# A change to a kernel

A Trainium2 kernel in raw Bass. Each change is traced through the code before it is run; then its result is given, and at the end why.

## The inputs

From the reference program:

~~~python
kernel_name = 'mk_xattn_ffn_d1_seqx_r4_6466b8'
~~~

The reference program's inputs, by name, type and shape:

~~~text
x: float32 [16, 128, 512]
ctx_2048: float32 [16, 128, 512]
L0_xattn_Wq: float32 [512, 512]
L0_xattn_Wk: float32 [128, 512]
L0_xattn_Wv: float32 [128, 512]
L0_xattn_Wfc: float32 [512, 512]
L0_xattn_bfc: float32 [512]
L0_ffn_w_gating: float32 [2, 512, 2048]
L0_ffn_w_linear: float32 [2048, 512]
~~~

## The kernel

This version passes the check below. Parts that the changes do not touch are left out, as marked.

~~~python
from contextlib import ExitStack
import concourse.bass as bass
from concourse import mybir
F32 = mybir.dt.float32
F32R = mybir.dt.float32r
F16 = mybir.dt.float16
BF16 = mybir.dt.bfloat16
FP8 = mybir.dt.float8e4
ALU = mybir.AluOpType
ACT = mybir.ActivationFunctionType
AX_X = mybir.AxisListType.X
P = 128
D = 512
KT = D // P
BATCHES = 16
SEQ = 128
NB = 4
TOK = NB * SEQ
BLOCKS = BATCHES // NB
HEADS, GROUPS, HD = 32, 8, 16
HPG = HEADS // GROUPS
PAIRS = GROUPS // 2
HIDDEN = 2048
HT = HIDDEN // P
# ... lines 25 to 27 left out
TILES = NB * GROUPS
LAG = 3
PBUF = LAG + 1
VPARTS = 3
VW = VPARTS * HD + 1
UHEADS = 2 * HPG
USES = HEADS // UHEADS
CHUNK = 1024
MAX_ROWS = 4
SROWS = 96
W_KV, W_Q, W_FC, W_GATE, W_LIN = 0, 1, 3, 5, 5 + HT
CHUNKS = W_LIN + HT // 2
W_EARLY = 8
# ... lines 41 to 49 stand in the diff
        def sb(name, shape, dt):
            return ctx.enter_context(nc.sbuf_tensor(name, shape, dt))
        def shared(first, second):
            with ExitStack() as inner:
                a = [inner.enter_context(nc.sbuf_tensor(*s)) for s in first]
            b = [ctx.enter_context(nc.sbuf_tensor(*s)) for s in second]
            return a + b
        def sem(name):
            return ctx.enter_context(nc.semaphore(name))
        wk = sb("wk", [P, 2, KT, P], F32R)
        wv = sb("wv", [P, KT, 2, P], F32R)
        wq = sb("wq", [P, 2, KT, D], F32R)
        wfc = sb("wfc", [P, 2, KT, D], F32R)
        wgate8 = sb("wgate8", [P, HT, KT, 2, P], FP8)
        wlin8 = sb("wlin8", [P, HT, D], FP8)
        bias = sb("bias", [P, D], F32)
        ident = sb("ident", [P, P], F32)
        max_sel = sb("max_sel", [P, 2, P], F32)
        half_neg = sb("half_neg", [P, NB], F32)
        stage, act8 = shared([("stage", [P, 2, CHUNK], F32)], [("act8", [P, HT, TOK], FP8)])
        xin = sb("xin", [P, NB, D], F32)
        x1 = sb("x1", [P, NB, D], F32)
        xn2 = sb("xn2", [P, D], F32)
        cin = sb("cin", [P, KT, TOK], F32)
        cq = sb("cq", [P, 2, KT, TOK], F32R)
# ... lines 75 to 77 left out
        khl = sb("khl", [P, 2, TOK], F32R)
        xn, qs = shared([("xn", [P, 2, D], F32)], [("qs", [P, PAIRS, HPG, TOK], F32R)])
        ks = sb("ks", [P, PAIRS, 2, TOK], F32R)
        vt = sb("vt", [P, NB, GROUPS, VW], BF16)
        vhalf, vsum, vrest, gate, ff, prod = shared(
            [("vhalf", [P, NB, P], F32), ("vsum", [P, NB, P], F32), ("vrest", [P, NB, P], F32)],
# ... lines 84 to 90 stand in the diff
        aoT = sb("aoT", [P, 2, KT, P], F32R)
        x2T = sb("x2T", [P, KT, TOK], FP8)
        y = sb("y", [P, D], BF16)
        bn1 = sb("bn1", [P, NB, 6], F32)
        mv1 = sb("mv1", [P, NB, 2], F32)
        var1 = sb("var1", [P, NB], F32)
        rstd1 = sb("rstd1", [P, NB], F32)
        bn2 = sb("bn2", [P, 6], F32)
        mv2 = sb("mv2", [P, 2], F32)
        var2 = sb("var2", [P, 1], F32)
        rstd2 = sb("rstd2", [P, 1], F32)
        bank = [ctx.enter_context(nc.psum_tensor(f"bank{i}", [P, D], F32)) for i in range(8)]
        A, T, O, G = bank[0:2], bank[2:4], bank[4:6], bank[6:8]
        x_in = [sem(f"x_in{b}") for b in range(NB)]
        c_in = sem("c_in")
        w_in = [sem(f"w_in{i}") for i in range(2)]
        b_in = sem("b_in")
        k_stacked = sem("k_stacked")
        q_stacked = sem("q_stacked")
        m_stacked = sem("m_stacked")
        stored = [sem(f"stored{b}") for b in range(NB)]
        zeroed = sem("zeroed")
        filled = sem("filled")
        consts = sem("consts")
        w_hi = sem("w_hi")
        w_used = sem("w_used")
        sel_in = sem("sel_in")
        c_hi, c_lo = sem("c_hi"), sem("c_lo")
        stat1, mv1_ok, var1_ok, rstd1_ok, xn_ok = (
            sem("stat1"), sem("mv1_ok"), sem("var1_ok"), sem("rstd1_ok"), sem("xn_ok"))
        xT_done, xT_hi, xT_lo = sem("xT_done"), sem("xT_hi"), sem("xT_lo")
        k_done, k_hi, k_lo = sem("k_done"), sem("k_hi"), sem("k_lo")
        v_done, v_half, v_sum, v_hi, v_rest, v_mid, v_ok = (
            sem("v_done"), sem("v_half"), sem("v_sum"), sem("v_hi"), sem("v_rest"), sem("v_mid"), sem("v_ok"))
        q_done, q_hi, q_lo = sem("q_done"), sem("q_hi"), sem("q_lo")
        xb_ok = sem("xb_ok")
        s_done, max_ok, mhi_ok, mneg_ok, mT_done, mrow_ok = (
            sem("s_done"), sem("max_ok"), sem("mhi_ok"), sem("mneg_ok"), sem("mT_done"), sem("mrow_ok"))
        st_done, p32_ok, phi_ok, plo_ok = sem("st_done"), sem("p32_ok"), sem("phi_ok"), sem("plo_ok")
        pv_done, osum_ok, orec_ok, ao_ok = sem("pv_done"), sem("osum_ok"), sem("orec_ok"), sem("ao_ok")
        aoT_done, aoT_hi, aoT_lo, fc_done = sem("aoT_done"), sem("aoT_hi"), sem("aoT_lo"), sem("fc_done")
        x1_ok, stat2, mv2_ok, var2_ok, rstd2_ok, xn2_ok, x2T_done, x2T_ok = (
            sem("x1_ok"), sem("stat2"), sem("mv2_ok"), sem("var2_ok"), sem("rstd2_ok"), sem("xn2_ok"),
            sem("x2T_done"), sem("x2T_ok"))
        gate_done, ff_done, gate_ok, ff_ok, gelu_ok, prod_ok, act_ok = (
            sem("gate_done"), sem("ff_done"), sem("gate_ok"), sem("ff_ok"), sem("gelu_ok"), sem("prod_ok"),
            sem("act_ok"))
        lin_done, y_ok, out_ok = sem("lin_done"), sem("y_ok"), sem("out_ok")
        def tok(b):
            return slice(b * SEQ, (b + 1) * SEQ)
        def is_first(t):
            return isinstance(t, int) and t == 0
        block = ctx.enter_context(nc.Block())
        @block.sync
        def _(sp):
            def load_chunk(c):
                if c >= 2:
                    sp.wait_ge(w_used, c - 1)
                sp.dma_start(stage[:, c % 2, :], w_d[c]).then_inc(w_in[c % 2], 16)
            def stack_k(t):
                sp.wait_ge(k_lo, t + 1)
                if is_first(t):
                    sp.wait_ge(zeroed, 1)
                for pair in range(PAIRS):
                    for par in range(2):
                        for slot, part in enumerate((0, 0, 1)):
# ... lines 157 to 165 stand in the diff
                                     cq[32 * pair:32 * pair + 32, part, js, :].bitcast(F32)).then_inc(q_stacked, 16)
            def stack_max(t, i):
                sp.wait_ge(mrow_ok, NB * t + i + 1)
# ... lines 169 to 175 stand in the diff
            def next_input(t, i):
                sp.wait_ge(xb_ok, NB * t + i + 1)
# ... lines 178 to 207 stand in the diff
            for c in (W_Q + 1, W_FC, W_FC + 1):
                load_chunk(c)
            moves(0, False)
            with sp.Fori(1, BLOCKS - 1) as t:
                moves(t, False)
            moves(BLOCKS - 1, True)
            for i in range(NB):
                store(BLOCKS - 1, i)
            for i in range(NB):
                sp.wait_ge(stored[i], 16 * BLOCKS)
        @block.tensor
        def _(pe):
            def three(out, a, b, first, last):
                pe.matmul(out, a[1], b[0], start=first, stop=False)
                pe.matmul(out, a[0], b[1], start=False, stop=False)
                return pe.matmul(out, a[0], b[0], start=False, stop=last)
            def project_k(t):
                if is_first(t):
                    pe.wait_ge(w_used, W_KV + 1)
                else:
                    pe.wait_ge(phi_ok, TILES * t)
                for k in range(KT):
                    pe.wait_ge(c_lo, KT * t + k + 1)
                    mm = three(T[0][:, :], [wk[:, p, k, :] for p in range(2)], [cq[:, p, k, :] for p in range(2)],
                               k == 0, k == KT - 1)
                mm.then_inc(k_done, 1)
            def project_v(t):
                if not is_first(t):
                    pe.wait_ge(orec_ok, NB * USES * t)
                for b in range(NB):
                    out = O[b // 2][:, 2 * P * (b % 2):2 * P * (b % 2) + 2 * P]
                    for k in range(KT):
                        for part in (1, 0):
                            mm = pe.matmul(out, cq[:, part, k, tok(b)], wv[:, k, :, :].rearrange("p a n -> p (a n)"),
                                           start=k == 0 and part == 1, stop=k == KT - 1 and part == 0)
                    if b % 2:
                        mm.then_inc(v_done, 1)
            def turn_x(t, b):
                pe.wait_ge(xn_ok, NB * t + b + 1)
                if b == 0 and not is_first(t):
                    pe.wait_ge(mrow_ok, NB * t)
                if b >= 2:
                    pe.wait_ge(xT_lo, NB * t + b - 1)
                if is_first(t) and b == 0:
                    pe.wait_ge(consts, 1)
                for k in range(KT):
                    mm = pe.transpose(A[b % 2][:, k * P:(k + 1) * P], xn[:, b % 2, k * P:(k + 1) * P], ident[:, :])
                mm.then_inc(xT_done, 1)
            def project_q(t, j):
                if j == 0:
                    pe.wait_ge(xT_lo, NB * t + NB)
                    if is_first(t):
                        pe.wait_ge(w_used, W_Q + 2)
                if j >= 2:
                    pe.wait_ge(q_lo, HPG * t + j - 1)
                for k in range(KT):
                    mm = three(A[j % 2][:, :], [wq[:, p, k, j * P:(j + 1) * P] for p in range(2)],
                               [xT[:, p, k, :] for p in range(2)], k == 0, k == KT - 1)
                mm.then_inc(q_done, 1)
            def scores(t, i, s):
                pair, j0 = s // 2, 2 * (s % 2)
# ... lines 269 to 281 stand in the diff
                pe.wait_ge(mneg_ok, NB * t + i + 1)
                pe.transpose(A[0][:, 0:P], mneg[:, :].bitcast(F32), ident[:, :]).then_inc(mT_done, 1)
            def scores_t(t, n):
                i, g = divmod(n, GROUPS)
                if g == 0:
                    pe.wait_ge(m_stacked, 16 * MAX_ROWS * (NB * t + i + 1))
                    if is_first(t) and i == 0:
                        pe.wait_ge(sel_in, 1)
                if n >= 2:
                    pe.wait_ge(phi_ok, TILES * t + n - 1)
                pe.matmul(T[n % 2][:, :], ks[0:SROWS + MAX_ROWS, g // 2, g % 2, tok(i)],
                          qs[0:SROWS + MAX_ROWS, g // 2, :, tok(i)], start=True, stop=True).then_inc(st_done, 1)
            def weigh_values(t, n):
                i, g = divmod(n, GROUPS)
                m = n // 2
                pe.wait_ge(plo_ok, TILES * t + n + 1)
                if n == 0:
                    pe.wait_ge(v_ok, t + 1)
                if n % 2 == 0 and m >= 2:
                    pe.wait_ge(orec_ok, NB * USES * t + m - 1)
                for j in range(HPG):
                    c = (HPG * (n % 2) + j) * VW
                    out = O[m % 2][:, c:c + VW]
                    pe.matmul(out, plo[:, n % PBUF, tok(j)], vt[:, i, g, :], start=True, stop=False)
                    mm = pe.matmul(out, phi[:, n % PBUF, tok(j)], vt[:, i, g, :], start=False, stop=True)
                mm.then_inc(pv_done, 1)
            def turn_out(t, i):
                pe.wait_ge(ao_ok, USES * (NB * t + i + 1))
# ... lines 310 to 313 left out
                for k in range(KT):
                    mm = pe.transpose(G[1][:, k * P:(k + 1) * P], ao[:, k * P:(k + 1) * P], ident[:, :])
                mm.then_inc(aoT_done, 1)
            def project_out(t, i):
                pe.wait_ge(aoT_lo, NB * t + i + 1)
                if is_first(t) and i == 0:
                    pe.wait_ge(w_used, W_FC + 2)
                for k in range(KT):
                    mm = three(G[1][:, :], [aoT[:, p, k, :] for p in range(2)], [wfc[:, p, k, :] for p in range(2)],
                               k == 0, k == KT - 1)
                mm.then_inc(fc_done, 1)
            def turn_x2(t, i):
                pe.wait_ge(xn2_ok, NB * t + i + 1)
                for k in range(KT):
                    mm = pe.transpose(G[1][:, k * P:(k + 1) * P], xn2[:, k * P:(k + 1) * P], ident[:, :])
                mm.then_inc(x2T_done, 1)
            turn = pe.alloc_register("turn")
# ... lines 331 to 335 left out
            def up(f, u):
                count = in_register(HT * f + u if u else NB * (f + 1))
                pe.wait_ge(w_used, W_LIN)
                pe.wait_ge(gate_ok if u else x2T_ok, count)
                for k in range(KT):
                    mm = pe.matmul(G[0][:, :], wgate8[:, u, k, 0, :], x2T[:, k, :], start=k == 0, stop=k == KT - 1)
                mm.then_inc(gate_done, 1)
                if u:
                    pe.wait_ge(w_used, W_LIN)
                    pe.wait_ge(ff_ok, count)
                for k in range(KT):
                    mm = pe.matmul(G[1][:, :], wgate8[:, u, k, 1, :], x2T[:, k, :], start=k == 0, stop=k == KT - 1)
                mm.then_inc(ff_done, 1)
            def down(f, i, lo, hi):
                if lo == hi:
                    return
                if lo == 0:
                    count = in_register(NB * f + i if i else HT * (f + 1))
                    pe.wait_ge(w_used, CHUNKS)
                    pe.wait_ge(y_ok if i else act_ok, count)
                for h in range(lo, hi):
# ... lines 357 to 372 stand in the diff
                for j in range(1, HPG):
                    project_q(t, j)
# ... lines 375 to 408 stand in the diff
            turn_x2(f, NB - 1)
            for u in range(HT):
                up(f, u)
# ... lines 412 to 414 left out
        def _(act):
            def weight_hi(c, pairs):
                act.wait_ge(w_in[c % 2], 16 * (c // 2 + 1))
# ... lines 418 to 429 stand in the diff
                    act.copy(vhalf[:, 2 * h:2 * h + 2, :],
                             O[h][:, :].rearrange("p (b a n) -> p b a n", b=2, a=2)[:, :, 1, :]).then_inc(v_half, 1)
            def values_hi(t):
                act.wait_ge(v_sum, 2 * t + 2)
                act.copy(vt[:, :, :, 0:HD], vsum[:, :, :].rearrange("p b (g d) -> p b g d", g=GROUPS)).then_inc(v_hi, 1)
            def values_mid(t):
                act.wait_ge(v_rest, t + 1)
                act.copy(vt[:, :, :, HD:2 * HD],
# ... lines 438 to 443 stand in the diff
                if not is_first(t):
                    act.wait_ge(k_stacked, 16 * K_MOVES * t)
                act.copy(khl[:, 0, :], T[0][:, :]).then_inc(k_hi, 1)
            def queries_hi(t, j):
                act.wait_ge(q_done, HPG * t + j + 1)
# ... lines 449 to 455 stand in the diff
                    act.wait_ge(plo_ok, TILES * t + n - PBUF + 1)
                act.activation(p32[:, n % PBUF, :], T[n % 2][:, :], ACT.Exp, scale=QUARTER).then_inc(p32_ok, 1)
                if n >= PBUF:
                    act.wait_ge(pv_done, TILES * t + n - PBUF + 1)
                act.activation(phi[:, n % PBUF, :], T[n % 2][:, :], ACT.Exp, scale=QUARTER).then_inc(phi_ok, 1)
            def out_hi(t, i):
                act.wait_ge(aoT_done, NB * t + i + 1)
                act.copy(aoT[:, 0, :, :], G[1][:, :].rearrange("p (k n) -> p k n", k=KT)).then_inc(aoT_hi, 1)
            def x2_out(t, i):
                act.wait_ge(consts, 1)
                act.wait_ge(x2T_done, NB * t + i + 1)
                act.activation(x2T[:, :, tok(i)], G[1][:, :].rearrange("p (k n) -> p k n", k=KT), ACT.Copy,
                               saturate=False).then_inc(x2T_ok, 1)
            def up_out(f, u):
# ... lines 470 to 472 left out
                if u == 0:
                    act.wait_ge(v_ok, f + 2 if not (isinstance(f, int) and f == BLOCKS - 1) else BLOCKS)
                act.copy(gate[:, u % 2, :], G[0][:, :]).then_inc(gate_ok, 1)
                act.wait_ge(ff_done, HT * f + u + 1)
                act.copy(ff[:, u % 2, :], G[1][:, :]).then_inc(ff_ok, 1)
                act.wait_ge(gate_ok, HT * f + u + 1)
                act.activation(gate[:, u % 2, :], gate[:, u % 2, :], ACT.Gelu_apprx_tanh).then_inc(gelu_ok, 1)
            def down_out(f, i):
                act.wait_ge(lin_done, NB * f + i + 1)
# ... lines 482 to 540 stand in the diff
            for u in range(HT):
                up_out(f, u)
            for i in range(NB):
                down_out(f, i)
        @block.vector
        def _(dve):
            def low(dst, src, high):
                return dve.tensor_tensor(dst, src, high.bitcast(F32), ALU.subtract)
            def weight_lo(c, triples):
                dve.wait_ge(w_hi, c + 1)
                for dst, src, high in triples:
                    ins = low(dst, src, high)
                ins.then_inc(w_used, 1)
            def square_lo(c, w, h):
                rows = slice(2 * h, 2 * h + 2)
                weight_lo(c, [(w[:, 1, rows, :], stage[:, c % 2, :].rearrange("p (k n) -> p k n", k=2), w[:, 0, rows, :])])
            def weight_fp8(c):
# ... lines 558 to 563 left out
                dve.tensor_scalar(dst, stage[:, c % 2, :], FP8_MAX, -FP8_MAX, ALU.min, ALU.max,
                                  saturate=False).then_inc(w_used, 1)
            def chunk(c):
                if c < W_GATE:
# ... lines 568 to 590 stand in the diff
                dve.wait_ge(k_hi, t + 1)
                low(khl[:, 1, :], T[0][:, :], khl[:, 0, :]).then_inc(k_lo, 1)
            def values_sum(t):
                for h in range(2):
                    dve.wait_ge(v_half, 2 * t + h + 1)
                    dve.tensor_tensor(vsum[:, 2 * h:2 * h + 2, :],
                                      O[h][:, :].rearrange("p (b a n) -> p b a n", b=2, a=2)[:, :, 0, :],
                                      vhalf[:, 2 * h:2 * h + 2, :], ALU.add).then_inc(v_sum, 1)
            def xT_low(t, b):
                dve.wait_ge(xT_hi, NB * t + b + 1)
                low(xT[:, 1, :, tok(b)], A[b % 2][:, :].rearrange("p (k n) -> p k n", k=KT),
                    xT[:, 0, :, tok(b)]).then_inc(xT_lo, 1)
            def queries_lo(t, j):
                dve.wait_ge(q_hi, HPG * t + j + 1)
                low(cq[:, 1, j, :], A[j % 2][:, :], cq[:, 0, j, :]).then_inc(q_lo, 1)
            def maxima(t, i, s):
# ... lines 607 to 613 stand in the diff
                dve.wait_ge(max_ok, TILES * t + GROUPS * (i + 1))
                dve.tensor_scalar(mneg[:, 0:HEADS], flat, NEG, None, ALU.mult).then_inc(mhi_ok, 1)
# ... lines 616 to 630 stand in the diff
                dve.tensor_tensor(ao[:, u * P:(u + 1) * P].rearrange("p (h d) -> p h d", h=UHEADS),
                                  osum[:, b, :].rearrange("p (h d) -> p h d", h=UHEADS),
                                  orec[:, b, :].rearrange("p (h o) -> p h o", o=1).broadcast_to([P, UHEADS, HD]),
                                  ALU.mult).then_inc(ao_ok, 1)
            def out_lo(t, i):
                dve.wait_ge(aoT_hi, NB * t + i + 1)
                low(aoT[:, 1, :, :], G[1][:, :].rearrange("p (k n) -> p k n", k=KT), aoT[:, 0, :, :]).then_inc(aoT_lo, 1)
            def residual(t, i):
# ... lines 639 to 643 left out
                dve.wait_ge(consts, 1)
# ... lines 645 to 659 left out
                dve.wait_ge(prod_ok, HT * f + u + 1)
                dve.tensor_scalar(act8[:, u, :], prod[:, u % 2, :], FP8_MAX, -FP8_MAX, ALU.min, ALU.max,
                                  saturate=False).then_inc(act_ok, 1)
# ... lines 663 to 696 stand in the diff
                    for c in range(W_FC, W_EARLY):
                        chunk(c)
                for u in range(HT):
                    if not first:
# ... lines 701 to 724 stand in the diff
                        finish(t - 1, i - 1)
                    if g == 5 and 1 <= i < NB:
                        out_lo(t, i - 1)
                    if g == 7 and 1 <= i < NB:
# ... lines 729 to 740 stand in the diff
            norm2_apply(f, NB - 1)
            for u in range(HT):
                product(f, u)
# ... lines 744 to 749 left out
        def _(pool):
            def rstd(dst, var, n):
                return pool.tensor_tensor(dst, var, half_neg[:, 0:n], ALU.pow)
            def norm_rstd(t, b):
                pool.wait_ge(var1_ok, NB * t + b + 1)
                rstd(rstd1[:, b:b + 1], var1[:, b:b + 1], 1).then_inc(rstd1_ok, 1)
# ... lines 756 to 758 left out
            def values_parts(t):
                def part(n):
                    return vt[:, :, :, n * HD:(n + 1) * HD]
                rest = vrest[:, :, :].rearrange("p b (g d) -> p b g d", g=GROUPS)
                pool.wait_ge(v_hi, t + 1)
                pool.tensor_tensor(rest, vsum[:, :, :].rearrange("p b (g d) -> p b g d", g=GROUPS), part(0),
# ... lines 765 to 767 left out
            def weights_lo(t, n):
                pool.wait_ge(phi_ok, TILES * t + n + 1)
                pool.tensor_tensor(plo[:, n % PBUF, :], p32[:, n % PBUF, :], phi[:, n % PBUF, :],
                                   ALU.subtract).then_inc(plo_ok, 1)
            def add_bias(t, i):
                if is_first(t):
                    pool.wait_ge(x_in[i], 16)
# ... lines 775 to 787 stand in the diff
                    if n < TILES:
                        weights_lo(t, n)
                    if g == 5 and 1 <= i < NB:
# ... lines 791 to 796 stand in the diff
            pool.memset(mneg[:, :].bitcast(F32), 0.0)
            pool.memset(vt[:, :, :, VW - 1:VW], 1.0)
            pool.memset(half_neg[:, :], -0.5)
# ... lines 800 to 803 left out
            rows = max_sel[SROWS:P, :, :]
            pool.affine_select(out=rows, in_=rows, compare_op=ALU.not_equal, fill=1.0, base=0,
                               pattern=[[-1, 2], [0, P]], channel_multiplier=1).then_inc(filled, 1)
            pool.wait_ge(filled, 4)
            pool.affine_select(out=rows, in_=rows, compare_op=ALU.not_equal, fill=1.0, base=-2,
                               pattern=[[-1, 2], [0, P]], channel_multiplier=1).then_inc(consts, 1)
# ... lines 810 to 818 stand in the diff
    import concourse.bacc as bacc
    from concourse.bass_utils import run_bass_kernel_spmd
    def host(name):
        return np.asarray(inputs[name])
    x = host("x").reshape(BLOCKS, NB, SEQ, D)
    ctx = host("ctx_2048").reshape(BLOCKS, TOK, KT, P).transpose(0, 3, 2, 1)
    wk = host("L0_xattn_Wk").T.reshape(KT, P, P).transpose(1, 0, 2)
    wv = host("L0_xattn_Wv").T.reshape(KT, P, P).transpose(1, 0, 2)
    wq = host("L0_xattn_Wq").reshape(GROUPS, HPG, HD, KT, P).transpose(4, 3, 1, 0, 2)
    wfc = host("L0_xattn_Wfc").T.reshape(KT, P, D).transpose(1, 0, 2)
    gate = host("L0_ffn_w_gating").reshape(2, KT, P, HT, P).transpose(3, 2, 1, 0, 4)
    lin = host("L0_ffn_w_linear").reshape(HT // 2, 2, P, D).transpose(0, 2, 1, 3)
    w = np.concatenate([
        np.concatenate([wk.reshape(1, P, -1), wv.reshape(1, P, -1)], axis=2),
        wq.reshape(P, 2, CHUNK).transpose(1, 0, 2),
# ... lines 834 to 845 left out
~~~

## The check

Each version is built for the chip and then run in the instruction-level simulator with its race detector on. The run must end, and the outputs must be finite and agree with the reference within bounds. A version can fail by a data race, a semaphore race, a deadlock, NaN or inf, wrong values, a read of memory that it has not written, or a refusal by the build. The simulator fills memory that was never written with NaN and refuses most reads of bytes that still belong to an earlier tile. The race detector takes semaphore waits and drains, with what follows from them, as order. Queue order serves between TensorE's matmuls and transposes, except in the row-tile case below; on another engine it does not order a compute instruction's write after an earlier compute instruction's read, whatever the distance. It also counts as data races, when nothing orders them, two engines on one PSUM bank and 32-partition quadrant, reads included; two matmuls from different row tiles of one tiling mode into one bank and quadrant; and two Pool instructions in which different Q7 cores both read or both write the same 16 partitions, the cores being counted from each operand's start partition. A wait on an engine's compute instruction covers its earlier compute instructions. Most reads of SBUF or PSUM bytes last written under another tensor's name are refused, padding included.

## Change 1, to the kernel above

~~~diff
--- before.py
+++ after.py
@@ -41,9 +41,11 @@
 LIN_PIECES = [(0, 0), (0, 2), (2, 4), (4, 6), (6, 8), (8, 11), (11, 14), (14, 16)]
 SLOTS = TILES + LAG + 1
 K_MOVES = PAIRS * 2 * 3
-Q_MOVES = 2 * PAIRS * 3
-SCORES_AFTER = [5, 6, 7, 8]
-MAX_AFTER = 11
+Q_MOVES = PAIRS * 3
+SCORES_BESIDE = {3: [(0, 0), (0, 1)], 4: [(0, 2), (0, 3)], 5: [(0, 4), (0, 5)], 6: [(0, 6), (0, 7)],
+                 8: [(1, 0)], 9: [(1, 1)], 10: [(1, 2)], 11: [(1, 3)], 12: [(1, 4)], 13: [(1, 5)],
+                 14: [(1, 6)], 15: [(1, 7)]}
+MAX_BESIDE = 8
 def xattn_ffn_kernel(nc, x_d, ctx_d, w_d, bfc_d, out_d):
     ctx = ExitStack()
     with ctx:
@@ -84,7 +86,7 @@
             [("gate", [P, 2, TOK], BF16), ("ff", [P, 2, TOK], BF16), ("prod", [P, 2, TOK], BF16)])
         mx = sb("mx", [P, 2, PAIRS, HPG], F32)
         mneg = sb("mneg", [P, P], F32R)
-        mrow = sb("mrow", [64, P], F32R)
+        mrow = sb("mrow", [64, 2, P], F32R)
         osum = sb("osum", [P, 2, P], F32)
         orec = sb("orec", [P, 2, UHEADS], F32)
         ao = sb("ao", [P, D], F32)
@@ -157,9 +159,8 @@
                             src, dst = 32 * pair + HD * par, 32 * slot + HD * par
                             sp.dma_start(ks[dst:dst + HD, pair, par, :].bitcast(F32),
                                          khl[src:src + HD, part, :].bitcast(F32)).then_inc(k_stacked, 16)
-            def stack_q(t, half):
-                js = slice(2 * half, 2 * half + 2)
-                sp.wait_ge(q_lo, HPG * t + 2 * half + 2)
+            def stack_q(t, js):
+                sp.wait_ge(q_lo, HPG * t + js.stop)
                 for pair in range(PAIRS):
                     for slot, part in enumerate((0, 1, 0)):
                         sp.dma_start(qs[32 * slot:32 * slot + 32, pair, js, :].bitcast(F32),
@@ -169,7 +170,7 @@
                 n = PAIRS * HPG
                 for r in range(MAX_ROWS):
                     sp.dma_start(qs[SROWS + r:SROWS + r + 1, :, :, tok(i)].rearrange("o a j k -> o (a j) k").bitcast(F32),
-                                 mrow[r * n:(r + 1) * n, :].bitcast(F32)).then_inc(m_stacked, 16)
+                                 mrow[r * n:(r + 1) * n, i % 2, :].bitcast(F32)).then_inc(m_stacked, 16)
             def store(f, i):
                 sp.wait_ge(out_ok, NB * f + i + 1)
                 sp.dma_start(out_d[f, i], x1[:, i, :]).then_inc(stored[i], 16)
@@ -178,30 +179,39 @@
                 sp.dma_start(xin[:, i, :], x_d[t + 1, i]).then_inc(x_in[i], 16)
             def moves(t, last):
                 first = is_first(t)
+                if not last:
+                    sp.wait_ge(c_lo, KT * (t + 1))
+                    sp.dma_start(cin[:, :, :], ctx_d[t + 1]).then_inc(c_in, 16)
                 stack_k(t)
-                if not last:
-                    sp.dma_start(cin[:, :, :], ctx_d[t + 1]).then_inc(c_in, 16)
-                stack_q(t, 0)
-                stack_q(t, 1)
-                if first:
+                if first:
+                    stack_q(t, slice(0, HPG // 2))
+                    stack_q(t, slice(HPG // 2, HPG))
                     for c in range(W_FC + 2, W_EARLY):
                         load_chunk(c)
+                else:
+                    stack_q(t, slice(0, HPG))
                 stack_max(t, 0)
+                if not first:
+                    stack_max(t, 1)
                 for n in range(SLOTS):
                     i, g = divmod(n, GROUPS)
                     if first and W_EARLY + n < CHUNKS:
                         load_chunk(W_EARLY + n)
+                    if first and n == 2:
+                        stack_max(t, 1)
+                    if g == 2 and 1 <= i < NB - 1:
+                        stack_max(t, i + 1)
                     if g == 2 and i and not first:
                         store(t - 1, i - 1)
-                    if g == 6 and i + 1 < NB:
-                        stack_max(t, i + 1)
                     if g == 6 and i and not last:
                         next_input(t, i - 1)
                 if not last:
                     next_input(t, NB - 1)
+            for b in range(2):
+                sp.dma_start(xin[:, b, :], x_d[0, b]).then_inc(x_in[b], 16)
             load_chunk(W_KV)
             sp.dma_start(cin[:, :, :], ctx_d[0]).then_inc(c_in, 16)
-            for b in range(NB):
+            for b in range(2, NB):
                 sp.dma_start(xin[:, b, :], x_d[0, b]).then_inc(x_in[b], 16)
             load_chunk(W_Q)
             sp.dma_start(bias[:, :], bfc_d.partition_broadcast(P)).then_inc(b_in, 16)
@@ -269,13 +279,13 @@
                 n = GROUPS * i + s
                 if n == 0:
                     pe.wait_ge(k_stacked, 16 * K_MOVES * (t + 1))
-                    pe.wait_ge(q_stacked, 16 * Q_MOVES * (t + 1))
+                    pe.wait_ge(q_stacked, 16 * Q_MOVES * (t + 2))
                 if n >= 2:
                     pe.wait_ge(max_ok, TILES * t + n - 1)
-                if i and s == 0:
+                if i and s == 1:
                     pe.wait_ge(mrow_ok, NB * t + i)
                 for j in range(2):
-                    mm = pe.matmul(A[s % 2][:, 2 * SEQ * j:2 * SEQ * (j + 1)], qs[0:SROWS, pair, j0 + j, tok(i)],
+                    mm = pe.matmul(A[(s + 1) % 2][:, 2 * SEQ * j:2 * SEQ * (j + 1)], qs[0:SROWS, pair, j0 + j, tok(i)],
                                    ks[0:SROWS, pair, :, tok(i)], start=True, stop=True)
                 mm.then_inc(s_done, 1)
             def turn_max(t, i):
@@ -357,16 +367,19 @@
                     mm = pe.matmul(G[0][:, :], act8[:, h, tok(i)], wlin8[:, h, :], start=h == 0, stop=h == HT - 1)
                 if hi == HT:
                     mm.then_inc(lin_done, 1)
-            def step(t):
+            def step(t, last):
                 first = is_first(t)
+                if first:
+                    turn_x(t, 0)
+                    turn_x(t, 1)
                 project_k(t)
                 if not first:
                     turn_out(t - 1, NB - 1)
                 project_v(t)
+                turn_x(t, 2)
                 if not first:
                     project_out(t - 1, NB - 1)
-                for b in range(NB):
-                    turn_x(t, b)
+                turn_x(t, 3)
                 project_q(t, 0)
                 if not first:
                     turn_x2(t - 1, NB - 1)
@@ -375,34 +388,36 @@
                 for u in range(HT):
                     if not first:
                         up(t - 1, u)
-                    if u in SCORES_AFTER:
-                        s = 2 * SCORES_AFTER.index(u)
-                        scores(t, 0, s)
-                        scores(t, 0, s + 1)
-                    if u == MAX_AFTER:
+                    if u == MAX_BESIDE:
                         turn_max(t, 0)
+                    for i, s in SCORES_BESIDE.get(u, []):
+                        scores(t, i, s)
                 for n in range(SLOTS):
                     i, g = divmod(n, GROUPS)
-                    if g < 4 and i + 1 < NB:
-                        scores(t, i + 1, 2 * g)
-                        scores(t, i + 1, 2 * g + 1)
+                    if g == 0 and i + 1 < NB:
+                        turn_max(t, i + 1)
+                    if i + 2 < NB:
+                        scores(t, i + 2, g)
                     if n < TILES:
                         scores_t(t, n)
                     if not first and n < TILES:
                         down(t - 1, i, *LIN_PIECES[g])
                     if 0 <= n - LAG < TILES:
                         weigh_values(t, n - LAG)
-                    if g == 5 and i + 1 < NB:
-                        turn_max(t, i + 1)
                     if g == 4 and 1 <= i < NB:
                         turn_out(t, i - 1)
                     if g == 6 and 1 <= i < NB:
                         project_out(t, i - 1)
                     if g == 1 and i >= 2:
                         turn_x2(t, i - 2)
-            step(0)
-            with pe.Fori(1, BLOCKS) as t:
-                step(t)
+                    if n == TILES + 2 and not last:
+                        turn_x(t + 1, 0)
+                if not last:
+                    turn_x(t + 1, 1)
+            step(0, False)
+            with pe.Fori(1, BLOCKS - 1) as t:
+                step(t, False)
+            step(BLOCKS - 1, True)
             f = BLOCKS - 1
             turn_out(f, NB - 1)
             project_out(f, NB - 1)
@@ -418,12 +433,12 @@
                 for dst, src in pairs:
                     ins = act.copy(dst, src)
                 ins.then_inc(w_hi, 1)
-            def context_hi(t):
-                act.wait_ge(c_in, 16 * (t + 1))
-                if not is_first(t):
-                    act.wait_ge(q_stacked, 16 * Q_MOVES * t)
-                for k in range(KT):
-                    act.copy(cq[:, 0, k, :], cin[:, k, :]).then_inc(c_hi, 1)
+            def context_hi(t, k):
+                if k == 0:
+                    act.wait_ge(c_in, 16 * (t + 1))
+                    if not is_first(t):
+                        act.wait_ge(q_stacked, 16 * Q_MOVES * (t + 1))
+                act.copy(cq[:, 0, k, :], cin[:, k, :]).then_inc(c_hi, 1)
             def values_half(t):
                 for h in range(2):
                     act.wait_ge(v_done, 2 * t + h + 1)
@@ -438,6 +453,8 @@
                          vrest[:, :, :].rearrange("p b (g d) -> p b g d", g=GROUPS)).then_inc(v_mid, 1)
             def xT_high(t, b):
                 act.wait_ge(xT_done, NB * t + b + 1)
+                if b == 0 and not is_first(t):
+                    act.wait_ge(pv_done, TILES * t)
                 act.copy(xT[:, 0, :, tok(b)], A[b % 2][:, :].rearrange("p (k n) -> p k n", k=KT)).then_inc(xT_hi, 1)
             def keys_hi(t):
                 act.wait_ge(k_done, t + 1)
@@ -449,7 +466,7 @@
                 act.copy(cq[:, 0, j, :], A[j % 2][:, :]).then_inc(q_hi, 1)
             def max_rows(t, i):
                 act.wait_ge(mT_done, NB * t + i + 1)
-                act.copy(mrow[:, :], A[0][0:64, 0:P]).then_inc(mrow_ok, 1)
+                act.copy(mrow[:, i % 2, :], A[0][0:64, 0:P]).then_inc(mrow_ok, 1)
             def weights(t, n):
                 act.wait_ge(st_done, TILES * t + n + 1)
                 if n >= PBUF:
@@ -482,59 +499,69 @@
                 if i:
                     act.wait_ge(out_ok, NB * f + i)
                 act.copy(y[:, :], G[0][:, :]).then_inc(y_ok, 1)
-            def step(t):
+            def select_rows():
+                act.wait_ge(consts, 1)
+                act.wait_ge(zeroed, 1)
+                for pair in range(PAIRS):
+                    for b in range(NB):
+                        ins = act.copy(ks[SROWS:P, pair, :, tok(b)], max_sel[SROWS:P, :, :])
+                ins.then_inc(sel_in, 1)
+            def square_hi(c, w, h):
+                weight_hi(c, [(w[:, 0, 2 * h:2 * h + 2, :], stage[:, c % 2, :].rearrange("p (k n) -> p k n", k=2))])
+            def step(t, last):
                 first = is_first(t)
-                context_hi(t)
+                if first:
+                    for k in range(KT):
+                        context_hi(t, k)
+                xT_high(t, 0)
+                xT_high(t, 1)
+                if first:
+                    square_hi(W_Q, wq, 0)
+                    square_hi(W_Q + 1, wq, 1)
+                keys_hi(t)
                 if not first:
                     out_hi(t - 1, NB - 1)
-                if first:
-                    for c in range(2):
-                        ks_ = slice(2 * c, 2 * c + 2)
-                        weight_hi(W_Q + c, [(wq[:, 0, ks_, :], stage[:, (W_Q + c) % 2, :].rearrange("p (k n) -> p k n", k=2))])
-                keys_hi(t)
                 values_half(t)
-                for b in range(NB):
-                    xT_high(t, b)
+                xT_high(t, 2)
+                xT_high(t, 3)
                 values_hi(t)
                 values_mid(t)
+                if first:
+                    select_rows()
                 queries_hi(t, 0)
                 if not first:
                     x2_out(t - 1, NB - 1)
                 for j in range(1, HPG):
                     queries_hi(t, j)
                 if first:
-                    for c in range(2):
-                        ks_ = slice(2 * c, 2 * c + 2)
-                        weight_hi(W_FC + c, [(wfc[:, 0, ks_, :], stage[:, (W_FC + c) % 2, :].rearrange("p (k n) -> p k n", k=2))])
+                    square_hi(W_FC, wfc, 0)
+                    square_hi(W_FC + 1, wfc, 1)
                 for u in range(HT):
                     if not first:
                         up_out(t - 1, u)
-                    if u == MAX_AFTER:
+                    if u == MAX_BESIDE:
                         max_rows(t, 0)
                 for n in range(SLOTS):
                     i, g = divmod(n, GROUPS)
+                    if g == 0 and i + 1 < NB:
+                        max_rows(t, i + 1)
                     if g == 0 and i and not first:
                         down_out(t - 1, i - 1)
                     if n < TILES:
                         weights(t, n)
-                    if g == 5 and i + 1 < NB:
-                        max_rows(t, i + 1)
                     if g == 4 and 1 <= i < NB:
                         out_hi(t, i - 1)
                     if g == 1 and i >= 2:
                         x2_out(t, i - 2)
+                    if TILES - KT <= n < TILES and not last:
+                        context_hi(t + 1, n - TILES + KT)
             half = KT * P
             weight_hi(W_KV, [(wk[:, 0, :, :], stage[:, 0, 0:half].rearrange("p (k n) -> p k n", k=KT)),
                              (wv[:, :, 0, :], stage[:, 0, half:2 * half].rearrange("p (k n) -> p k n", k=KT))])
-            act.wait_ge(consts, 1)
-            act.wait_ge(zeroed, 1)
-            for pair in range(PAIRS):
-                for b in range(NB):
-                    ins = act.copy(ks[SROWS:P, pair, :, tok(b)], max_sel[SROWS:P, :, :])
-            ins.then_inc(sel_in, 1)
-            step(0)
-            with act.Fori(1, BLOCKS) as t:
-                step(t)
+            step(0, False)
+            with act.Fori(1, BLOCKS - 1) as t:
+                step(t, False)
+            step(BLOCKS - 1, True)
             f = BLOCKS - 1
             out_hi(f, NB - 1)
             x2_out(f, NB - 1)
@@ -568,23 +595,28 @@
                     square_lo(c, wfc, c - W_FC)
                 else:
                     weight_fp8(c)
-            def context_lo(t):
-                for k in range(KT):
-                    dve.wait_ge(c_hi, KT * t + k + 1)
-                    low(cq[:, 1, k, :], cin[:, k, :], cq[:, 0, k, :]).then_inc(c_lo, 1)
+            def context_lo(t, k):
+                dve.wait_ge(c_hi, KT * t + k + 1)
+                low(cq[:, 1, k, :], cin[:, k, :], cq[:, 0, k, :]).then_inc(c_lo, 1)
+            turn = dve.alloc_register("turn")
             def norm_stats(t, b):
+                count = NB * t + b + 1
                 dve.wait_ge(x_in[b], 16 * (t + 1))
                 dve.bn_stats(bn1[:, b, :], xin[:, b, :]).then_inc(stat1, 1)
-            def norm_var(t, b):
+                if not isinstance(count, int):
+                    dve.reg_mov(turn, count)
+                    count = turn
                 dve.wait_ge(consts, 1)
-                dve.wait_ge(stat1, NB * t + b + 1)
+                dve.wait_ge(stat1, count)
                 dve.bn_aggr(mv1[:, b, :], bn1[:, b, :]).then_inc(mv1_ok, 1)
-                dve.wait_ge(mv1_ok, NB * t + b + 1)
+                dve.wait_ge(mv1_ok, count)
                 dve.tensor_scalar(var1[:, b:b + 1], mv1[:, b, 1:2], EPS, None, ALU.add).then_inc(var1_ok, 1)
             def norm_apply(t, b):
                 dve.wait_ge(rstd1_ok, NB * t + b + 1)
                 if b >= 2:
                     dve.wait_ge(xT_done, NB * t + b - 1)
+                elif b == 0 and not is_first(t):
+                    dve.wait_ge(st_done, TILES * t)
                 dve.tensor_scalar(xn[:, b % 2, :], xin[:, b, :], mv1[:, b, 0:1], rstd1[:, b:b + 1],
                                   ALU.subtract, ALU.mult).then_inc(xn_ok, 1)
             def keys_lo(t):
@@ -607,7 +639,7 @@
                 pair, j0 = s // 2, 2 * (s % 2)
                 dve.wait_ge(s_done, TILES * t + GROUPS * i + s + 1)
                 dve.tensor_reduce(mx[:, :, pair, j0:j0 + 2].rearrange("p a j -> p j a"),
-                                  A[s % 2][:, :].rearrange("p (j a k) -> p j a k", j=2, a=2),
+                                  A[(s + 1) % 2][:, :].rearrange("p (j a k) -> p j a k", j=2, a=2),
                                   AX_X, ALU.max).then_inc(max_ok, 1)
             def negated(t, i):
                 flat = mx[:, :, :, :].rearrange("p a r j -> p (a r j)")
@@ -616,15 +648,17 @@
                 dve.wait_ge(mhi_ok, NB * t + i + 1)
                 dve.scalar_tensor_tensor(mneg[:, HEADS:2 * HEADS], flat, NEG, mneg[:, 0:HEADS].bitcast(F32),
                                          ALU.mult, ALU.subtract).then_inc(mneg_ok, 1)
-            def divide(t, m):
-                i, u = divmod(m, USES)
+            def sums(t, m):
                 b = m % 2
-                o = O[m % 2][:, 0:UHEADS * VW].rearrange("p (h c) -> p h c", h=UHEADS)
+                o = O[b][:, 0:UHEADS * VW].rearrange("p (h c) -> p h c", h=UHEADS)
                 dve.wait_ge(pv_done, TILES * t + 2 * m + 2)
                 dve.tensor_reduce(osum[:, b, :].rearrange("p (h d) -> p h d", h=UHEADS),
                                   o[:, :, 0:VPARTS * HD].rearrange("p h (a d) -> p h d a", a=VPARTS),
                                   AX_X, ALU.add).then_inc(osum_ok, 1)
                 dve.reciprocal(orec[:, b, :].rearrange("p (h o) -> p h o", o=1), o[:, :, VW - 1:VW]).then_inc(orec_ok, 1)
+            def divide(t, m):
+                i, u = divmod(m, USES)
+                b = m % 2
                 if u == 0 and not (is_first(t) and i == 0):
                     dve.wait_ge(aoT_done, NB * t + i)
                 dve.wait_ge(orec_ok, NB * USES * t + m + 1)
@@ -663,34 +697,35 @@
             def finish(f, i):
                 dve.wait_ge(y_ok, NB * f + i + 1)
                 dve.tensor_tensor(x1[:, i, :], x1[:, i, :], y[:, :], ALU.add).then_inc(out_ok, 1)
-            def step(t):
+            def step(t, last):
                 first = is_first(t)
-                context_lo(t)
+                if first:
+                    for b in range(2):
+                        norm_stats(t, b)
+                    for b in range(2):
+                        norm_apply(t, b)
+                    keys_values_lo()
+                    for k in range(KT):
+                        context_lo(t, k)
+                xT_low(t, 0)
+                xT_low(t, 1)
                 if first:
                     square_lo(W_Q, wq, 0)
                     square_lo(W_Q + 1, wq, 1)
-                else:
+                keys_lo(t)
+                if not first:
                     out_lo(t - 1, NB - 1)
-                for b in range(NB - 1):
-                    norm_stats(t, b)
-                for b in range(NB - 1):
-                    norm_var(t, b)
-                keys_lo(t)
-                norm_apply(t, 0)
-                norm_apply(t, 1)
+                norm_stats(t, 2)
+                norm_apply(t, 2)
                 values_sum(t)
+                xT_low(t, 2)
                 if not first:
                     residual(t - 1, NB - 1)
-                xT_low(t, 0)
-                norm_apply(t, 2)
-                norm_stats(t, NB - 1)
-                norm_var(t, NB - 1)
-                xT_low(t, 1)
-                xT_low(t, 2)
-                norm_apply(t, NB - 1)
+                norm_stats(t, 3)
+                norm_apply(t, 3)
                 if not first:
                     norm2_apply(t - 1, NB - 1)
-                xT_low(t, NB - 1)
+                xT_low(t, 3)
                 for j in range(HPG):
                     queries_lo(t, j)
                 if first:
@@ -701,24 +736,24 @@
                         product(t - 1, u)
                         if u:
                             act_fp8(t - 1, u - 1)
-                    if u in SCORES_AFTER:
-                        s = 2 * SCORES_AFTER.index(u)
-                        maxima(t, 0, s)
-                        maxima(t, 0, s + 1)
-                        if s + 2 == GROUPS:
-                            negated(t, 0)
+                    for i, s in SCORES_BESIDE.get(u, []):
+                        maxima(t, i, s)
+                        if s == GROUPS - 1:
+                            negated(t, i)
                 if not first:
                     act_fp8(t - 1, HT - 1)
                 for n in range(SLOTS):
                     i, g = divmod(n, GROUPS)
-                    if g < 4 and i + 1 < NB:
-                        maxima(t, i + 1, 2 * g)
-                        maxima(t, i + 1, 2 * g + 1)
                     m, odd = divmod(n - LAG - 2, 2)
-                    if not odd and 0 <= m < NB * USES:
+                    dividing = not odd and 0 <= m < NB * USES
+                    if dividing:
+                        sums(t, m)
+                    if i + 2 < NB:
+                        maxima(t, i + 2, g)
+                    if dividing:
                         divide(t, m)
-                    if g == 3 and i + 1 < NB:
-                        negated(t, i + 1)
+                    if g == GROUPS - 1 and i + 2 < NB:
+                        negated(t, i + 2)
                     if first and W_EARLY + n < CHUNKS:
                         chunk(W_EARLY + n)
                     if g == 1 and i and not first:
@@ -729,12 +764,21 @@
                         residual(t, i - 1)
                     if g == 0 and i >= 2:
                         norm2_apply(t, i - 2)
+                    if not last:
+                        if n in (22, 30):
+                            norm_stats(t + 1, (n - 22) // 8)
+                        if TILES - KT <= n < TILES:
+                            context_lo(t + 1, n - TILES + KT)
+                        if n in (TILES, TILES + 2):
+                            norm_apply(t + 1, (n - TILES) // 2)
             half = KT * P
             kv = [stage[:, 0, h * half:(h + 1) * half].rearrange("p (k n) -> p k n", k=KT) for h in range(2)]
-            weight_lo(W_KV, [(wk[:, 1, :, :], kv[0], wk[:, 0, :, :]), (wv[:, :, 1, :], kv[1], wv[:, :, 0, :])])
-            step(0)
-            with dve.Fori(1, BLOCKS) as t:
-                step(t)
+            def keys_values_lo():
+                weight_lo(W_KV, [(wk[:, 1, :, :], kv[0], wk[:, 0, :, :]), (wv[:, :, 1, :], kv[1], wv[:, :, 0, :])])
+            step(0, False)
+            with dve.Fori(1, BLOCKS - 1) as t:
+                step(t, False)
+            step(BLOCKS - 1, True)
             f = BLOCKS - 1
             out_lo(f, NB - 1)
             residual(f, NB - 1)
@@ -775,13 +819,15 @@
                 else:
                     pool.wait_ge(stored[i], 16 * t)
                 pool.tensor_tensor(x1[:, i, :], xin[:, i, :], bias[:, :], ALU.add).then_inc(xb_ok, 1)
-            def step(t):
+            def step(t, last):
                 first = is_first(t)
-                for b in range(NB - 1):
-                    norm_rstd(t, b)
+                if first:
+                    norm_rstd(t, 0)
+                    norm_rstd(t, 1)
+                norm_rstd(t, 2)
                 if not first:
                     norm2_rstd(t - 1, NB - 1)
-                norm_rstd(t, NB - 1)
+                norm_rstd(t, 3)
                 values_parts(t)
                 for n in range(SLOTS):
                     i, g = divmod(n, GROUPS)
@@ -791,6 +837,8 @@
                         add_bias(t, i - 1)
                     if g == 7 and 1 <= i < NB:
                         norm2_rstd(t, i - 1)
+                    if n in (22, 30) and not last:
+                        norm_rstd(t + 1, (n - 22) // 8)
                 add_bias(t, NB - 1)
             pool.memset(ident[:, :], 0.0).then_inc(filled, 1)
             pool.memset(max_sel[:, :, :], 0.0).then_inc(filled, 1)
@@ -810,9 +858,10 @@
             pool.wait_ge(consts, 1)
             pool.memset(ks[:, :, :, :].bitcast(F32), 0.0).then_inc(zeroed, 1)
             pool.wait_ge(b_in, 16)
-            step(0)
-            with pool.Fori(1, BLOCKS) as t:
-                step(t)
+            step(0, False)
+            with pool.Fori(1, BLOCKS - 1) as t:
+                step(t, False)
+            step(BLOCKS - 1, True)
             norm2_rstd(BLOCKS - 1, NB - 1)
 def kernel(**inputs):
     import numpy as np
~~~

### Trace

Step 1. Hunks in order, no judgement yet.
- Constants: `Q_MOVES` 24 to 12; `SCORES_BESIDE` and `MAX_BESIDE` replace the old score schedule.
- `mrow` becomes [64, 2, P], and rows are indexed by `i % 2`.
- SP: `stack_q` takes a slice; `stack_max` reads `mrow[..., i % 2, :]`; `moves` loads `cin` earlier and issues `stack_max` earlier.
- PE: `scores` uses `A[(s + 1) % 2]` and waits on `mrow_ok` at s == 1. `turn_max` moves to g == 0. Part of the next block's `turn_x` is pulled into this step.
- ACT: per-k `context_hi`, a `pv_done` wait in `xT_high`, two `mrow` slots, `select_rows`, `square_hi`.
- DVE: per-k `context_lo`, merged `norm_stats`, an `st_done` wait in `norm_apply`, `sums` split from `divide`, new order.
- Pool: `norm_rstd` for the next block at n = 22 and 30.
- All four compute engines: last iteration peeled.

Step 2. Do the `q_stacked` counts agree? Step 0 calls `stack_q` twice, 12 DMAs each, so 24. Each later step adds 12, making 12(t+2) after step t. `scores` waits `16 * Q_MOVES * (t + 2)`, which is 384 at t=0 and 576 at t=1. `context_hi(t+1)` waits the same value as `scores` in step t. Each is the full total of everything issued so far, and the next step's `stack_q` needs `q_lo`, which follows those waits. The count closes.

Step 3. May `cin` and `cq` be overwritten early? SP waits `c_lo` ≥ 4(t+1) before loading `cin` for t+1, so both readers are done. `context_hi(t+1, k)` runs at n = 28..31 after the `q_stacked` wait at k == 0, so the DMAs reading `cq` are finished. `context_lo` follows `c_hi`. Closed by those lines.

Step 4. Banks `A`. Scores s=0 uses A[1], s=1 uses A[0], s=7 uses A[0]. `turn_max(t, 0)` at u=8 writes A[0] after `mneg_ok`, which follows all eight maxima. Scores (1,0) take A[1] with `max_ok` ≥ 32t+7, covering s=6. Scores (1,1) take A[0] and wait `mrow_ok` ≥ 4t+1. At n=0 `turn_max(t, 1)`, then scores (2,0) and (2,1), repeat this; n=8 and n=16 likewise. `turn_x(t+1, 0)` waits `mrow_ok` ≥ 4(t+1). `turn_x(t+1, 1)` writes A[1], whose last maxima precede the final `mneg_ok` already waited for on PE. The banks hold.

Step 5. `mx` and `mneg`, single buffers. `maxima(t, 1, 0)` overwrites `mx` after `negated(t, 0)` read it on the same engine, where queue order does not serve. It waits `s_done` of scores (1,0), which PE issues after `turn_max(t, 0)` waited `mneg_ok`; that orders it. The next `negated` writes `mneg` after `s_done` values whose matmuls follow `turn_max` on PE. Both close.

Step 6. `xn` and `qs` share bytes. `norm_apply(t+1, 0)` waits `st_done` ≥ 32(t+1), so every `scores_t` has read `qs`. Afterwards `stack_q` rewrites rows 0..95 and `stack_max` rows 96..99 for each `tok(i)` before they are read. No stale name is read.

Step 7. `mrow` slots. `max_rows(t, 2)` rewrites slot 0, read by the DMAs of `stack_max(t, 0)`. Its `mT_done` comes from `turn_max(t, 2)` at n=8, after `scores_t(t, 0)` waited for `m_stacked`. That protects the slot only if the `m_stacked` wait really means that the DMAs of image 0 have finished.

Step 8. Does it mean that? Increments: each `stack_max` issues four DMAs with `.then_inc(m_stacked, 16)`, 64 in all. Wait: `pe.wait_ge(m_stacked, 16 * MAX_ROWS * (NB * t + i + 1))`, so 64 for t=0, i=0, and 320 for t=1, i=0. `stack_max(t, 1)` is held only by `sp.wait_ge(mrow_ok, NB * t + i + 1)`, value 4t+2.

Where does that value come from? `max_rows(t, 1)` at ACT n=0 follows `mT_done` from `turn_max(t, 1)`. PE at n=0 now issues `turn_max(t, 1)`, then scores (2,0), and only then `scores_t(t, 0)` with its `m_stacked` wait. `turn_max` waits `mneg_ok` from DVE, and nothing on that chain waits for `m_stacked`. Before the change `turn_max(t, i + 1)` stood at g == 5, behind `scores_t` at g == 0, so one image's four DMAs had landed before the next image's could be issued. That order is gone.

Step 9. Does anything else delay the second group? In steps t ≥ 1 SP runs `stack_max(t, 0)` and directly `stack_max(t, 1)`. In step 0 the latter stands at n == 2 behind `load_chunk(10)`, which waits `w_used` ≥ 9. That comes from DVE's chunk 8 at n=0, which follows `maxima(0, 2, 0)`. Scores (2,0) precede `scores_t(0, 0)` on PE, so this does not include the `m_stacked` wait either.

The DMAs share one queue, but the Trainium skill's page on DMA bandwidth and descriptors says completion is not FIFO per issuing engine. It also says that two DMAs in flight on one semaphore can let an early wait pass, and asks for one semaphore per in-flight slot. So eight DMAs may be in flight, and the wait for 320 can be met by increments of image 1 while a row of image 0 is missing.

Step 10. Is it confined to one place? At n=8, `turn_max(t, 2)` precedes `scores_t(t, 8)`, which waits for image 1's count, and SP issues `stack_max(t, 2)` on `mrow_ok` 4t+3. The same overlap arises at n=16 with image 3. Image 3's own wait at n=24 asks for the full total and is sound. The slot protection of step 7 and the reads of `qs` rows 96..99 rest on the weakened waits.

Step 11. Remaining places. `x_in[b]` stays one semaphore per b; `next_input(t, 0)` at SP n=14 precedes `norm_stats(t+1, 0)` at n=22. `norm_rstd` keeps b order 0,1,2,3, so `var1_ok` counts match. In step 0 `keys_values_lo` precedes `context_lo`, and PE waits `w_used` ≥ 1; no cycle appears. `select_rows` gives `sel_in` before the first `scores_t`. Parts of `xT`'s placement are left out and are not judged.

Step 12. Forecast: the ordering of memory otherwise holds, and values in a benign timing would be right. The fault met is the `m_stacked` wait, which increments of the next image's DMAs can satisfy. It exists from step 0's first `scores_t`, irrespective of timing for a detector that takes waits and drains, with what follows from them, as order. A semaphore race is expected first; a data race on `qs` or `mrow` is its consequence and the second candidate.

Verdict before the run: it fails with a semaphore race (chance of passing: 10 in 100).

### Result

The version failed with a semaphore race.

~~~text
SemaphoreRace: SP (I-263) increments semaphore 110:m_stacked from 320 to 336 and is not ordered after PE (I-1602)'s wait for it >= 320, which can be met by SP (I-256) (incremented it to 272), SP (I-257) (incremented it to 288), SP (I-258) (incremented it to 304), SP (I-259) (incremented it to 320) and also by SP (I-257) (incremented it to 288), SP (I-258) (incremented it to 304), SP (I-259) (incremented it to 320) and this update: on hardware the wait may pass after either.
~~~

## Trying a fix

Step 8 found this fault. SP's I-256 to I-259 are one image's four row copies, ending at 320; I-263 is the next image's fourth, lifting 320 to 336 only if one of the earlier copies is still missing. With `mrow` now having two slots, `m_stacked` needs one semaphore for each parity.

~~~diff
--- before.py
+++ after.py
@@ -110,5 +110,5 @@
         k_stacked = sem("k_stacked")
         q_stacked = sem("q_stacked")
-        m_stacked = sem("m_stacked")
+        m_stacked = [sem(f"m_stacked{i}") for i in range(2)]
         stored = [sem(f"stored{b}") for b in range(NB)]
         zeroed = sem("zeroed")
@@ -171,5 +171,5 @@
                 for r in range(MAX_ROWS):
                     sp.dma_start(qs[SROWS + r:SROWS + r + 1, :, :, tok(i)].rearrange("o a j k -> o (a j) k").bitcast(F32),
-                                 mrow[r * n:(r + 1) * n, i % 2, :].bitcast(F32)).then_inc(m_stacked, 16)
+                                 mrow[r * n:(r + 1) * n, i % 2, :].bitcast(F32)).then_inc(m_stacked[i % 2], 16)
             def store(f, i):
                 sp.wait_ge(out_ok, NB * f + i + 1)
@@ -295,5 +295,5 @@
                 i, g = divmod(n, GROUPS)
                 if g == 0:
-                    pe.wait_ge(m_stacked, 16 * MAX_ROWS * (NB * t + i + 1))
+                    pe.wait_ge(m_stacked[i % 2], 16 * MAX_ROWS * (NB // 2 * t + i // 2 + 1))
                     if is_first(t) and i == 0:
                         pe.wait_ge(sel_in, 1)
~~~

Each semaphore gains 64 per image, twice a step, so the waits ask for 64(2t + i//2 + 1). The next increment on a parity needs a later `mT_done`, which PE gives only after the wait for the previous image of that parity. One more semaphore is needed, and PE's distinct wait values in the loop fall from four to two. The main risk is a hidden second fault in the moved `xT` or `xn` work, or a left-out use of `m_stacked`. Chance of passing: 82 in 100.

The patched version passed the check.

The pass confirms the split by parity in the simulator; the patched version was not run on a chip. It cures the fault: both images' copies may still be in flight, for one more semaphore. The same lines mend images 2 and 3, and no other such place is printed. In the cause, "the next image's fourth" is false: a rise from 320 to 336 is its first. So is "only if one of the earlier copies is still missing": here all four had counted.

## Why change 1 failed

The deciding rule is in the message and on the Trainium skill's DMA page: completion is not FIFO per issuing engine, and DMAs in flight on one semaphore can let a wait pass early. Where the wait counts increments of DMAs, an increment that it did not count is harmless only when ordered after the wait or after the increments that it counted. Before the change, `turn_max(t, i + 1)` at g == 5, behind the wait at g == 0, gave the first of these. A chip could multiply with a stale row of `qs`; that was not run.

The trace in hindsight. Step 8 decided it, with the wait value 320 and `turn_max` moved ahead of the wait; step 9 added the completion rule. Step 4 is false in "n=8 and n=16 likewise": at n=16, i + 2 = 4, so `if i + 2 < NB` admits no scores there; of that pattern only `turn_max(t, 3)` runs.

Step 12's "It exists from step 0's first `scores_t`" is not confirmed. The reported pair is in t=1, and in step 0 the second group stands behind `load_chunk(10)`, which depends on `weight_fp8`, partly left out. Step 9's step-0 argument rests on those lines.

The result settles that the t=1 overlap counts. The overlaps of step 10 follow from the code but are not named by the message. The data race ranked second was not reported; the patched version closes its cause.

To carry over. When a change lets a second group of DMAs be issued before the consumer's wait for the first group, check whether both groups increment one semaphore; a wait for the first group's count proves that group only if the second group's increments are ordered after that wait or after the first group's increments.
